# A change to a kernel

A Trainium2 kernel in raw Bass. Each change is traced through the code before it is run; then its result is given, and at the end why.

## The inputs

From the reference program:

~~~python
kernel_name = 'mk_metaformer_d1_conv_nchw256_r2_008c9d'
~~~

The reference program's inputs, by name, type and shape:

~~~text
x: float32 [4, 128, 32, 32]
L0_conv_qkv_cmp_w: float32 [128, 384]
L0_conv_qkv_cmp_b: float32 [384]
L0_conv_qkv_slc_w: float32 [128, 384]
L0_conv_qkv_slc_b: float32 [384]
L0_conv_cmpk_w1: float32 [2048, 256]
L0_conv_cmpk_b1: float32 [256]
L0_conv_cmpk_w2: float32 [256, 128]
L0_conv_cmpk_b2: float32 [128]
L0_conv_cmpv_w1: float32 [2048, 256]
L0_conv_cmpv_b1: float32 [256]
L0_conv_cmpv_w2: float32 [256, 128]
L0_conv_cmpv_b2: float32 [128]
L0_conv_pos_embed: float32 [1, 16, 128]
L0_conv_win_qkv_w: float32 [128, 384]
L0_conv_win_qkv_b: float32 [384]
L0_conv_win_proj_w: float32 [128, 128]
L0_conv_win_proj_b: float32 [128]
L0_conv_win_bias_table: float32 [169, 4]
L0_conv_proj_cmp_w: float32 [128, 128]
L0_conv_proj_cmp_b: float32 [128]
L0_conv_proj_slc_w: float32 [128, 128]
L0_conv_proj_slc_b: float32 [128]
L0_conv_gate_w1: float32 [128, 32]
L0_conv_gate_b1: float32 [32]
L0_conv_gate_w2: float32 [32, 3]
L0_conv_gate_b2: float32 [3]
L0_ffn_Wr: float32 [128, 8]
L0_ffn_br: float32 [8]
L0_ffn_ln_g: float32 [8, 128]
L0_ffn_ln_b: float32 [8, 128]
L0_ffn_W1: float32 [8, 128, 512]
L0_ffn_b1: float32 [8, 512]
L0_ffn_W2: float32 [8, 512, 128]
L0_ffn_b2: float32 [8, 128]
~~~

## The kernel

This version passes the check below. Parts that the changes do not touch are left out, as marked.

~~~python
import concourse.bass as bass
from concourse import mybir
import itertools
from contextlib import ExitStack
F32 = mybir.dt.float32
U32 = mybir.dt.uint32
ALU = mybir.AluOpType
ACT = mybir.ActivationFunctionType
AX = mybir.AxisListType
B, C, H, W = 4, 128, 32, 32
# ... lines 11 to 16 stand in the diff
NPOS = KS * KS
NBH = (H - KS) // 2 + 1
NB = NBH * NBH
M0, M1 = 128, NB - 128
# ... lines 21 to 26 left out
NQ = 4
# ... lines 28 to 40 left out
NRING = 3
PSLOT = 6
O_LAG = 6
# ... lines 44 to 52 left out
NTILE = [2 * len(g) * N // 128 + E - 1 for g in BATCH]
# ... lines 54 to 62 left out
TSTEP = 24
# ... lines 64 to 92 left out
ROW_GB, ROW_BR = ROW_STEP + TSTEP, ROW_STEP + TSTEP + 3
ROW_BASE1 = ROW_BR + E
NROW = ROW_BASE1 + E
def psum_plan():
    plan, uses = {}, [0] * 8
    def put(bank, name):
        plan[name] = (bank, uses[bank])
        uses[bank] += 1
    def around(banks):
        turn = itertools.cycle(banks)
        def fill(*names):
            for name in names:
                put(next(turn), name)
        return fill
    def scores(s, t, b):
        for k in range(2):
            put(2 * (t % 2) + k, f"S{s}{t}{'ab'[k]}@{b}")
    def turned(s, t, b):
        for k in range(2):
            put(4 + k, f"T{s}{t}{'ab'[k]}@{b}")
# ... lines 113 to 124 stand in the diff
                scores("c", t + 1, b)
            extra(*compressed_extras(b, t))
            if t >= NT + 1:
                put(0, f"SW{t - NT - 1}@{b}")
        extra = around((4, 5, 6, 7))
        if h < B:
            put(3, f"mk@{h}")
# ... lines 132 to 195 left out
    return ([f"fh{k}"] if 0 <= k - H_LAG < NALL else []) + [f"fx{k}"]
def compressed_extras(b, t):
# ... lines 198 to 207 stand in the diff
        names += [f"{n}@{prev}" for n in before_it.get(t, ())]
        names += [f"{n}@{b}" for n in late_head.get(t, ())]
    return names + [f"{n}@{b}" for n in own.get(t, ())]
# ... lines 211 to 220 left out
def build(nc, x, wqkv_c, wqkv_s, wqkv_w, w1k, w1v, w2k, w2v, gate_w1, gate_w2, projs, wr, fw1, fw2, fb1,
          fgb, fb2, bias_tab, cols_d, rows_d, ident_d, bias_d, before_d, pad_d, xs_d, z_d, t_d, out):
    plan, fills = psum_plan()
    with ExitStack() as ctx:
# ... lines 225 to 231 left out
        w1_sb = sb("w1_sb", [128, E * WPK])
# ... lines 233 to 238 left out
        gw2_sb = sb("gw2_sb", [128, NQ * 3])
# ... lines 240 to 242 left out
        before = sb("before", [128, 128])
# ... lines 244 to 246 left out
        rows = sb("rows", [128, NROW])
# ... lines 248 to 250 left out
        def col(name, p0=0, p1=128):
            return cols[p0:p1, COL[name]:COL[name] + 1]
        x_sb = sb("x_sb", [128, N])
# ... lines 254 to 270 left out
        hk = sb("hk", [128, 2, NB])
        hv = sb("hv", [128, 2, NB])
        r_gh = sb("r_gh", [128, N])
        gh = r_gh
# ... lines 275 to 277 left out
        b1k = sb("b1k", [128, 2])
# ... lines 279 to 287 left out
        PT = R[:, 0:2 * HEADS * PSLOT * 128].rearrange("p (a h n) -> p a h n", a=2, h=HEADS)
# ... lines 289 to 304 left out
        g_cmp, g_win = wx_room[:, 0:N], wx_room[:, N:2 * N]
# ... lines 306 to 339 left out
        mv = sb("mv", [128, NT, 2])
# ... lines 341 to 345 left out
        ge = sb("ge", [128, NT, 3])
# ... lines 347 to 378 left out
        w2_in, win_in, tail_in, ffn_in = sem("w2_in"), sem("win_in"), sem("tail_in"), sem("ffn_in")
# ... lines 380 to 384 left out
        xwin_ready = sem("xwin_ready")
# ... lines 386 to 394 left out
        xt_ready, xn_ready = sem("xt_ready"), sem("xn_ready")
# ... lines 396 to 409 left out
        def bank(name):
            k = plan[name][0]
            return ps[:, 512 * k:512 * k + 512]
        def filled(name):
            k, n = plan[name]
            return bank_full[k], n + 1
        def copied(name):
            k, n = plan[name]
            return bank_read[k], n + 2
        def full_sem(name):
            return bank_full[plan[name][0]]
        def read_sem(name):
            return bank_read[plan[name][0]]
# ... lines 423 to 439 left out
        def _(sp):
            sp.dma_start(x_sb[:, :], x[0, :, :]).then_inc(x_in, 16)
            sp.dma_start(ident[:, :], ident_d).then_inc(const_in, 16)
            sp.dma_start(cols[:, :], cols_d).then_inc(const_in, 16)
            sp.dma_start(rows[:, :], rows_d[0, :].partition_broadcast(128)).then_inc(const_in, 16)
# ... lines 445 to 451 left out
            sp.dma_start(w1k_sb, w1k.rearrange("(c s) n -> c s n", s=NPOS)).then_inc(wk_in, 16)
            sp.dma_start(w1v_sb, w1v.rearrange("(c s) n -> c s n", s=NPOS)).then_inc(wv_in, 16)
# ... lines 454 to 464 left out
            sp.dma_start(x_sb[:, :], x[1, :, :]).then_inc(x_in, 16)
            for b in range(B):
                if b + 2 < B:
                    sp.wait_ge(*filled(f"xt1@{b + 1}"))
                    sp.dma_start(x_sb[:, :], x[b + 2, :, :]).then_inc(x_in, 16)
# ... lines 470 to 472 left out
                for i in range(SEL_SP):
                    idx = sp.value_load(topc[0:1, i:i + 1], min_val=0, max_val=NBLK - 1)
# ... lines 475 to 481 stand in the diff
                                     fw2[:, C * c:C * c + C, :].rearrange("e p n -> p e n")).then_inc(ffn_in, 16)
                    sp.dma_start(fw_sb[:, :, O_B1:O_B1 + HC], fb1).then_inc(ffn_in, 16)
# ... lines 484 to 540 left out
        def _(pool):
# ... lines 542 to 545 left out
            gp.memset(gw2_sb[:, :], 0.0).then_inc(zeroed, 1)
# ... lines 547 to 549 left out
            for q in range(NQ):
                pool.dma_start(gw2_sb[GH * q:GH * q + GH, 3 * q:3 * q + 3], gate_w2).then_inc(win_in, 16)
# ... lines 552 to 555 left out
            def second_inverse_root(k, b):
                inverse_root(k)
                pool.wait_ge(rstd_ready, k + 1)
                gp.tensor_tensor(var2[:, 0, :], rstd[:, :], mv[:, :, 1], ALU.mult).then_inc(rstd2_step, 1)
# ... lines 560 to 562 left out
                gp.tensor_scalar(var2[:, 0, :], var2[:, 1, :], EPS_T, None, ALU.add).then_inc(rstd2_step, 1)
# ... lines 564 to 666 left out
        def _(act):
            sc = nc.scalar
            def copy_out(name, dst, src=None, bias=None, scale=1.0):
# ... lines 670 to 675 left out
                ins.then_inc(read_sem(name), 1)
            def image_by_tokens(h, i):
                copy_out(f"xt{i}@{h}", x_tok[h % 2][:, 4 * i:4 * i + 4, :].rearrange("p t c -> p (t c)"))
# ... lines 679 to 686 left out
            def router_input(b, i):
                copy_out(f"tt{i}@{b}", xtT[:, 512 * i:512 * i + 512])
            def window_queries(b, i):
                dst, n = wparts(qwT, i)
                copy_out(f"qw{i}@{b}", dst, bank(f"qw{i}@{b}")[:, 0:n], bias=col("bq_w"))
            def window_values(b, g):
# ... lines 693 to 699 left out
                last.then_inc(read_sem(name), 1)
            def window_keys(h, i):
                name = f"kw{i}@{h}"
                act.wait_ge(*filled(name))
                for k, (mask, bias) in enumerate((("even", "bk_we"), ("odd", "bk_wo"))):
                    dst, n = wparts(kbdw[:, k, :], i)
                    last = sc.activation(dst, bank(name)[:, 0:n], ACT.Identity, bias=col(bias), scale=col(mask))
                last.then_inc(read_sem(name), 1)
            def key_blocks(h):
                name = f"k2@{h}"
                act.wait_ge(*filled(name))
                act.wait_ge(zeroed, 5)
# ... lines 712 to 722 stand in the diff
                    last = sc.activation(hk[:, a, :], hk[:, a, :], ACT.Gelu, bias=b1k[:, a:a + 1])
                last.then_inc(hk_ready, 1)
            def gate_hidden(h):
                name = f"gh@{h}"
# ... lines 727 to 733 stand in the diff
                for h in range(HEADS):
                    name = f"S{s}{t}{'ab'[h // 2]}@{b}"
                    total = Z[:, t % NRING, h:h + 1] if s == "c" else Zs[:, t, h:h + 1]
                    last = sc.activation(Pb[t % NRING][:, h, 0:m], bank(name)[:, (h % 2) * m:(h % 2) * m + m], ACT.Exp,
                                         bias=nmx[:, t % NRING, h:h + 1], accum_out=total)
                    if h % 2:
                        last.then_inc(read_sem(name), 1)
            def second_chunk(b, s, t, m1):
                name = f"T{s}{t}b@{b}"
                act.wait_ge(*filled(name))
                dst = PT[0:m1, 1, :, 128 * (t % PSLOT):128 * (t % PSLOT) + 128]
                src = bank(name)[0:m1, :].rearrange("p (h n) -> p h n", h=HEADS)
                if s == "c":
                    sc.activation(dst, src, ACT.Copy, accum_out=impacc[0:m1, 1, t:t + 1]).then_inc(read_sem(name), 1)
                else:
                    sc.activation(dst, src, ACT.Copy).then_inc(read_sem(name), 1)
            def second_pay(b):
                act.wait_ge(xn_ready, b + 1)
                sc.activation(pay[:, 1, :, 0:C], pay[:, 0, :, 0:C], ACT.Copy).then_inc(pay2_ready, 1)
            def second_weight(b):
                act.wait_ge(ldif_ready, b + 1)
                sc.activation(ldif[:, 1, :], ldif[:, 0, :], ACT.Exp).then_inc(lexp_ready, 1)
            def opening():
# ... lines 757 to 763 left out
                for i in range(2):
                    queries(f"qc{i}@0", qT, i, 0)
# ... lines 766 to 775 stand in the diff
            def gates_by_rows(b):
                name = f"gb@{b}"
# ... lines 778 to 780 left out
            def compressed_tiles(b):
                h, prev = b + 1, b - 1
                for t in range(NT + F_LAG):
                    if t < NT:
                        exps(b, "c", t, NB)
                    if 0 <= t - C_LAG < NT:
                        second_chunk(b, "c", t - C_LAG, M1)
# ... lines 788 to 795 stand in the diff
                        for i in range(2):
                            router_input(prev, i)
                    if t == 3:
                        if h < B:
                            for i in range(2):
                                image_by_tokens(h, i)
                        if prev >= 0:
                            second_pay(prev)
# ... lines 804 to 813 stand in the diff
                            for i in range(2):
# ... lines 815 to 829 stand in the diff
                    if t == 10:
                        window_values(b, 2)
                        window_values(b, 3)
                        gates_by_channels(b, "gw", g_win)
            def window_stage(b):
                h = b + 1
                for g in range(NGRP + OW_LAG):
# ... lines 837 to 841 left out
                    if 0 <= g - PW_LAG < NGRP:
                        for p in pairs_of(g - PW_LAG):
# ... lines 844 to 846 left out
                            sc.activation(ptw[0:WTOK, p % 4, :, 0:np_],
                                          bank(name)[0:WTOK, :].rearrange("p (h n) -> p h n", h=HEADS)[:, :, 0:np_],
                                          ACT.Copy).then_inc(read_sem(name), 1)
                if h < B:
                    copy_out(f"mk@{h}", hk[:, :, :].rearrange("p a m -> p (a m)"), bank(f"mk@{h}")[:, 0:2 * NB])
            def selected_tiles(b):
                h = b + 1
                for t in range(NT + F_LAG):
# ... lines 855 to 860 left out
                    if t == O_LAG:
# ... lines 862 to 868 stand in the diff
                    if t == NT + 1 and h < B:
# ... lines 870 to 888 left out
            def expert_step(k):
# ... lines 890 to 897 left out
                for c in range(HC):
                    last = sc.activation(hT(n)[:, 128 * c:128 * c + 128], bank(f"fh{k}")[:, C * c:C * c + C], ACT.Gelu,
                                         bias=wx(n)[:, O_B1 + c:O_B1 + c + 1])
                last.then_inc(read_sem(f"fh{k}"), 1)
# ... lines 902 to 930 left out
        def _(dve):
# ... lines 932 to 950 left out
            def row_variances(eps):
# ... lines 952 to 955 left out
                ve.tensor_scalar(vpe[:, :], mv[:, :, 1], eps, None, ALU.add).then_inc(var_ready, 1)
# ... lines 957 to 963 left out
            def window_keys(h, i):
                name = f"kw{i}@{h}"
                dve.wait_ge(*filled(name))
                for k, mask in enumerate(("even", "odd")):
# ... lines 968 to 980 stand in the diff
            def gates(h):
                dve.wait_ge(gate_exp_ready, h + 1)
                link(ve.tensor_scalar(ge[:, :, :], ge[:, :, :], 1.0, None, ALU.add))
                ve.reciprocal(gtok[:, :, :], ge[:, :, :]).then_inc(gates_ready, 1)
                dve.wait_ge(gates_ready, h + 1)
# ... lines 986 to 993 left out
            def branch_output(b, s, i):
                name, scale = f"O{s}{i}@{b}", f"{'gc' if s == 'c' else 'zs'}{i}@{b}"
                dst, by = (ocT, g_cmp) if s == "c" else (osT, z_slc)
                dve.wait_ge(*copied(scale))
                dve.wait_ge(*filled(name))
                ve.tensor_tensor(dst[:, 512 * i:512 * i + 512], bank(name), by[:, 512 * i:512 * i + 512], ALU.mult)\
                  .then_inc(read_sem(name), 1)
# ... lines 1001 to 1015 left out
            def first_chunk(b, s, t):
                name = f"T{s}{t}a@{b}"
                dve.wait_ge(*filled(name))
                dst = PT[:, 0, :, 128 * (t % PSLOT):128 * (t % PSLOT) + 128]
                src = bank(name).rearrange("p (h n) -> p h n", h=HEADS)
                if s == "c":
                    ve.tensor_scalar(dst, src, 1.0, None, ALU.mult, ALU.add,
                                     accum_out=impacc[:, 0, t:t + 1]).then_inc(read_sem(name), 1)
                else:
                    ve.tensor_copy(dst, src).then_inc(read_sem(name), 1)
            def window_scores(b, g):
# ... lines 1027 to 1030 left out
                ve.scalar_tensor_tensor(
# ... lines 1032 to 1034 left out
                    op0=ALU.mult, op1=ALU.add).then_inc(read_sem(f"SW{g}@{b}"), 1)
# ... lines 1036 to 1046 left out
            def window_outputs(b, q):
# ... lines 1048 to 1057 left out
                last.then_inc(read_sem(name), 1)
            def top_blocks(b):
                name = f"imp@{b}"
                dve.wait_ge(*filled(name))
                ve.tensor_copy(imprun[0:1, 0, :], bank(name)[0:1, 0:NB]).then_inc(read_sem(name), 1)
# ... lines 1063 to 1097 left out
            def selected_values(b):
                flip(b, 1, "bv_s")
                ve.scalar_tensor_tensor(
                    out=vselT[:, :].rearrange("p (k i) -> p k i", i=NPOS), in0=kflip[:, :, 1, :],
                    scalar=col("m1"), in1=khalf[:, :, :], op0=ALU.mult, op1=ALU.add).then_inc(vselT_ready, 1)
            def image_half(b, j):
# ... lines 1104 to 1107 left out
                ve.tensor_tensor(t_tok[:, q, :].rearrange("p t c -> p (t c)"), bank(name),
                                 x_tok[b % 2][:, q, :].rearrange("p t c -> p (t c)"), ALU.add)\
                  .then_inc(read_sem(name), 1)
                dve.wait_ge(*copied(name))
                row_sums(t_tok, range(HT * j, HT * j + HT), t_ready if j and b + 1 < B else None)
            def router_logits(b):
                name = f"rt@{b}"
                dve.wait_ge(*filled(name))
                ve.tensor_tensor(lg[:, :, :], bank(name)[:, 0:NT * E].rearrange("p (t e) -> p t e", e=E),
                                 rows[:, ROW_BR:ROW_BR + E].unsqueeze(1).to_broadcast([128, NT, E]), ALU.add)\
                  .then_inc(read_sem(name), 1)
# ... lines 1119 to 1137 left out
            def router_counts(b):
# ... lines 1139 to 1147 left out
                ve.tensor_scalar(dest[:, :], dest[:, :], float(N), None, ALU.add).then_inc(dest_ready, 1)
            def ranks(b):
# ... lines 1150 to 1159 left out
                last.then_inc(read_sem(name), 1)
# ... lines 1161 to 1167 left out
            def payload(b):
                dve.wait_ge(xt_ready, b * 2 + 2)
# ... lines 1170 to 1175 left out
            def opening():
                for i in range(2):
                    dve.wait_ge(*copied(f"xt{i}@0"))
# ... lines 1179 to 1181 left out
                for i in range(2):
                    name = f"vc{i}@0"
                    dve.wait_ge(*filled(name))
                    ve.tensor_scalar(vcT[:, 16 * i:16 * i + 16, :].rearrange("p r c -> p (r c)"), bank(name),
                                     col("bv_c"), None, ALU.add).then_inc(read_sem(name), 1)
                window_keys(0, 0)
                window_keys(0, 2)
                dve.wait_ge(*filled("pb"))
                ve.tensor_copy(pos_rows, bank("pb")[:, 0:2 * C]).then_inc(read_sem("pb"), 1)
# ... lines 1191 to 1198 stand in the diff
                    if t < NT:
                        maxima(b, "c", t, NB)
                    if 1 <= t <= NT:
                        divide(b, t - 1)
                    if 0 <= t - C_LAG < NT:
# ... lines 1204 to 1216 stand in the diff
                            dve.wait_ge(*copied(f"xt{i}@{h}"))
                        row_sums(x_tok[h % 2])
# ... lines 1219 to 1222 left out
                    if t == 5 and h < B:
                        if prev >= 0:
                            dve.wait_ge(*filled(f"tt1@{prev}"))
# ... lines 1226 to 1231 stand in the diff
                        branch_output(b, "c", 0)
                    if t == 7 and prev >= 0:
# ... lines 1234 to 1240 left out
            def window_stage(b):
# ... lines 1242 to 1244 left out
                ve.tensor_reduce(impcol[0:M1, 1:2], impacc[0:M1, 1, :], AX.X, ALU.add).then_inc(impcol_ready, 1)
# ... lines 1246 to 1290 left out
            def step(ins):
# ... lines 1292 to 1305 left out
            def table_columns(q):
# ... lines 1307 to 1315 left out
                ve.tensor_tensor(tab[0:m, 1:2], tabf[0:m, 1:2], first, ALU.add).then_inc(tab_columns, 1)
            def table_rows(q):
                m, at_ = NTILE[q], NTILE[0] * q
# ... lines 1319 to 1323 left out
            def expert_step(k):
# ... lines 1325 to 1337 left out
                last.then_inc(read_sem(name), 1)
# ... lines 1339 to 1344 left out
            def result(b, halves):
                k = b % 2
                total = zz[k][0]
                for j in halves:
# ... lines 1349 to 1352 left out
                    ve.tensor_tensor(total[:, q], total[:, q], zz[k][1][:, q], ALU.add).then_inc(sum_half, 1)
                    dve.wait_ge(sum_half, 2 * b + j + 1)
                    ve.tensor_tensor(total[:, q], total[:, q], t_all[b][:, q], ALU.add).then_inc(sum_ready, 1)
# ... lines 1356 to 1403 left out
        def _(pe):
            mm, tr = nc.tensor.matmul, nc.tensor.transpose
            claimed = [0] * 8
            def claim(name):
                k, n = plan[name]
                assert n == claimed[k], (name, n, claimed[k])
                claimed[k] += 1
                pe.wait_ge(bank_read[k], n + 1)
            def transposes(name, srcs, k, m):
                claim(name)
                for j, src in enumerate(srcs):
                    last = tr(bank(name)[0:m, k * j:k * j + k], src, ident[0:k, 0:k])
                last.then_inc(full_sem(name), 1)
            def project(name, weights, rhs, n):
                claim(name)
# ... lines 1419 to 1428 stand in the diff
                    transposes(f"xh{i}@{h}", [xhat_tok[:, 4 * i + j, :] for j in range(4)], 128, 128)
            def block_projection(h, name, k):
# ... lines 1431 to 1433 left out
            def slc_queries(h):
                for i in range(2):
                    project(f"qs{i}@{h}", qkvs_sb[:, 0:C], pixels(i), 512)
            def gate_hidden(h):
# ... lines 1438 to 1442 left out
                last.then_inc(full_sem(name), 1)
            def window_projection(b, name, k, i):
                w0, nw = WPARTS[i]
                project(f"{name}{i}@{b}", qkvw_sb[:, C * k:C * k + C], xwin[:, w0:w0 + nw, 0:WTOK], nw * WTOK)
            def window_values(b, g):
# ... lines 1448 to 1453 left out
                last.then_inc(full_sem(name), 1)
            def key_layer(h, steps_):
                for step in steps_:
                    a, s = divmod(step, NPOS)
                    if step == 0:
                        for i in range(2):
                            pe.wait_ge(*copied(f"kc{i}@{h}"))
                        claim(f"mk@{h}")
                    r, c = divmod(s, KS)
                    last = mm(bank(f"mk@{h}")[:, NB * a:NB * a + NB], w1k_sb[:, s, C * a:C * a + C],
                              kcT[:, r:r + 2 * NBH - 1:2, c:c + 2 * NBH - 1:2],
                              start=(s == 0), stop=(s == NPOS - 1))
                    if step == 2 * NPOS - 1:
                        last.then_inc(full_sem(f"mk@{h}"), 1)
# ... lines 1468 to 1483 stand in the diff
                else:
                    pe.wait_ge(*copied(f"mk@{h}"))
                name = f"k2@{h}"
                claim(name)
# ... lines 1488 to 1503 stand in the diff
                        last = mm(bank(name)[0:m, C * i:C * i + C], hv[:, a, M0 * i:M0 * i + m], w2v_sb[:, a, :],
                                  start=(a == 0), stop=(a == 1))
                last.then_inc(full_sem(name), 1)
            def scores(b, s, t, m):
                q = qT if s == "c" else qTs
                for k in range(2):
# ... lines 1510 to 1512 left out
                    mm(bank(name)[:, 0:2 * m], q[p0:p0 + 64, 128 * t:128 * t + 128],
                       kbd[p0:p0 + 64, :, 0:m], start=True, stop=True).then_inc(full_sem(name), 1)
            def first_scores(h):
                pe.wait_ge(*copied(f"qc1@{h}"))
                pe.wait_ge(*copied(f"k2@{h}"))
# ... lines 1518 to 1526 left out
            def branch_output(b, s, i, chunks):
# ... lines 1528 to 1539 left out
                last.then_inc(full_sem(name), 1)
            def window_scores(b, g):
# ... lines 1542 to 1545 left out
                for i, p in enumerate(pairs_of(g)):
                    for j, w in enumerate(windows_of(p)):
                        for k in range(2):
# ... lines 1549 to 1552 left out
                            if i == len(pairs_of(g)) - 1 and j == len(windows_of(p)) - 1:
                                last.then_inc(wscore_half if k else full_sem(f"SW{g}@{b}"), 1)
            def window_turns(b, q):
                pe.wait_ge(wprob_ready, b * NGRP + q + 1)
                for i, p in enumerate(pairs_of(q)):
# ... lines 1558 to 1565 left out
                    last.then_inc(full_sem(name), 1)
            def window_outputs(b, q):
# ... lines 1568 to 1577 left out
                last.then_inc(full_sem(name), 1)
            def gates_by_channels(b, which, i):
                pe.wait_ge(gates_ready, b + 1)
                for j in range(2):
                    transposes(f"{which}{j}@{b}", [gtok[:, HT * j + t, i:i + 1].to_broadcast([128, 128]) for t in range(HT)], 128, 128)
# ... lines 1583 to 1587 left out
            def two_branches_by_tokens(b, j):
                if j == 0:
                    pe.wait_ge(*copied(f"gb@{b}"))
# ... lines 1591 to 1595 left out
                for t in range(HT):
                    for i, src in ((0, ocT), (2, owT)):
                        mm(bank(f"pj{j}@{b}")[:, C * t:C * t + C], src[:, 128 * (HT * j + t):128 * (HT * j + t) + 128],
                           proj_sb[:, i, :], start=False, stop=False)
            def third_branch_by_tokens(b, j):
                pe.wait_ge(*copied(f"Os{j}@{b}"))
                for t in range(HT):
# ... lines 1603 to 1612 stand in the diff
                name = f"rt@{b}"
                claim(name)
                pe.nop(nofuse=True)
                for t in range(NT):
                    last = mm(bank(name)[:, E * t:E * t + E], xtT[:, 128 * t:128 * t + 128], wr_sb[:, :],
                              start=True, stop=True)
                last.then_inc(full_sem(name), 1)
            def ranks(b):
                pe.wait_ge(picks_ready, b + 1)
                name = f"rk@{b}"
                claim(name)
                mm(bank(name)[:, 0:NT * E], before[:, :], picks[:, :, :], start=True, stop=False)
                last = mm(bank(name)[:, 0:NT * E], ones[:, :], cum[:, 0:NT, :], start=False, stop=True)
                if last_of_batch(b):
# ... lines 1627 to 1633 stand in the diff
                block_projection(0, "vc", 2)
                block_projection(0, "qc", 0)
                pe.wait_ge(win_in, 16 * (1 + NQ))
                gate_hidden(0)
                pe.wait_ge(xwin_ready, 1)
                for i in range(len(WPARTS)):
                    window_projection(0, "kw", 1, i)
# ... lines 1641 to 1647 left out
                last.then_inc(full_sem("pb"), 1)
                key_layer(0, range(2 * NPOS))
                pe.wait_ge(*copied("pb"))
                claim("pc")
                for a in range(2):
                    last = mm(bank("pc")[:, a:a + 1], pos_rows[:, C * a:C * a + C], col("quads"),
# ... lines 1654 to 1663 stand in the diff
                h, prev = b + 1, b - 1
                for t in range(NT + F_LAG):
                    if 0 <= t - T_LAG < NT:
                        turned_probabilities(b, "c", t - T_LAG, (M0, M1))
                    if t + 1 < NT:
                        scores(b, "c", t + 1, NB)
# ... lines 1670 to 1710 stand in the diff
                        if prev >= 0:
                            ranks(prev)
                    if t == 10:
                        window_values(b, 2)
                        window_values(b, 3)
                        gates_by_channels(b, "gw", 2)
                    if t >= NT + 1:
                        if t == NT + 1:
                            for i in range(len(WPARTS)):
                                pe.wait_ge(*copied(f"qw{i}@{b}"))
                                pe.wait_ge(*copied(f"kw{i}@{b}"))
                            pe.nop(nofuse=True)
                        window_scores(b, t - NT - 1)
            def window_stage(b):
# ... lines 1725 to 1731 left out
                mm(bank(name)[0:1, M0:NB], impcol[0:M1, 1:2], ident[0:M1, 0:M1], start=True, stop=True)\
                    .then_inc(full_sem(name), 1)
                branch_output(b, "c", 1, (M0, M1))
                for g in range(W_EARLY, NGRP + OW_LAG):
# ... lines 1736 to 1751 left out
                    if g == SEL_STEP:
# ... lines 1753 to 1760 left out
                        last.then_inc(full_sem(name), 1)
            def selected_tiles(b):
                h = b + 1
                for t in range(NT + F_LAG):
                    if 0 <= t - T_LAG < NT:
                        turned_probabilities(b, "s", t - T_LAG, (128, 128))
# ... lines 1767 to 1773 stand in the diff
                    if t == O_LAG + 1:
                        pe.wait_ge(*copied(f"vt@{b}"))
                        pe.nop(nofuse=True)
                        branch_output(b, "s", 0, (128, 128))
                    if t == O_LAG:
# ... lines 1779 to 1799 left out
            def table_rows(q):
# ... lines 1801 to 1806 left out
                last.then_inc(full_sem(f"tb{q}"), 1)
            def expert_step(k):
                n = k - H_LAG
                if 0 <= n < NALL:
# ... lines 1811 to 1817 left out
                    last.then_inc(full_sem(f"fh{k}"), 1)
# ... lines 1819 to 1836 left out
                last.then_inc(full_sem(name), 1)
# ... lines 1838 to 1841 left out
            def last_seam_and_experts(b):
                two_branches_by_tokens(b, 1)
                branch_output(b, "s", 1, (128, 128))
                expert_step(STEP_OS)
# ... lines 1846 to 1852 stand in the diff
                        ranks(b)
# ... lines 1854 to 1870 left out
def kernel(**inputs):
# ... lines 1872 to 1876 left out
    def put(name, v):
        v = v.reshape(-1)
        cols[:v.size, COL[name]] = v
# ... lines 1880 to 1883 left out
    for s, k in (("c", "cmp"), ("s", "slc"), ("w", "win")):
        bias = p[f"qkv_{k}_b" if s != "w" else "win_qkv_b"]
# ... lines 1886 to 1901 left out
    put("gate_b1", np.tile(p["gate_b1"], NQ))
# ... lines 1903 to 1912 left out
    rows = np.zeros((1, NROW), np.float32)
# ... lines 1914 to 1920 left out
    biases = np.zeros((HT, 3, HT, C), np.float32)
# ... lines 1922 to 1950 left out
~~~

## The check

Each version is built for the chip and then run in the instruction-level simulator with its race detector on. The run must end, and the outputs must be finite and agree with the reference within bounds. A version can fail by a data race, a semaphore race, a deadlock, NaN or inf, wrong values, a read of memory that it has not written, or a refusal by the build. The simulator fills memory that was never written with NaN and refuses most reads of bytes that still belong to an earlier tile. The race detector takes semaphore waits and drains, with what follows from them, as order. Queue order serves between TensorE's matmuls and transposes, except in the row-tile case below; on another engine it does not order a compute instruction's write after an earlier compute instruction's read, whatever the distance. It also counts as data races, when nothing orders them, two engines on one PSUM bank and 32-partition quadrant, reads included; two matmuls from different row tiles of one tiling mode into one bank and quadrant; and two Pool instructions in which different Q7 cores both read or both write the same 16 partitions, the cores being counted from each operand's start partition. A wait on an engine's compute instruction covers its earlier compute instructions. Most reads of SBUF or PSUM bytes last written under another tensor's name are refused, padding included.

## Change 1, to the kernel above

~~~diff
--- before.py
+++ after.py
@@ -11,6 +11,7 @@
 N = H * W
 NT = N // 128
 HT = NT // 2
+MW_SLOTS = 4
 HEADS, HD = 4, 32
 SCALE = HD ** -0.5
 KS = 4
@@ -113,12 +114,16 @@
     late = around((6, 0, 1, 2, 3, 7, 4, 5))
     every = around(range(8))
     every(*(f"{n}@0" for n in ("xt0", "xt1", "xh0", "xh1", "kc0", "kc1", "vc0", "vc1", "qc0", "qc1", "gh",
-                               "kw0", "kw1", "kw2")), "pb", "mk@0", "pc", "mv@0", "k2@0", "gv@0")
+                               "kw0", "kw1", "kw2")), "pb", "mk@0", "pc", "mv@0", "k2@0")
     scores("c", 0, 0)
     for b in range(B):
         h = b + 1
-        extra = around((6, 7))
+        put(6, f"mw@{b}")
         for t in range(NT + F_LAG):
+            if t == 0:
+                extra = around((7,))
+            if t == MW_SLOTS:
+                extra = around((7, 6))
             if 0 <= t - T_LAG < NT:
                 turned("c", t - T_LAG, b)
             if t + 1 < NT:
@@ -198,10 +203,10 @@
     h, prev = b + 1, b - 1
     following = {3: ("xt0", "xt1"), 6: ("xh0", "xh1"), 8: ("kc0", "kc1"), 9: ("vc0", "vc1")}
     before_it = {2: ("tt0", "tt1"), 3: ("rt",), 9: ("rk",)}
-    late_head = {0: ("gv", "kw0"), 1: ("kw1",), 4: ("kw2",)}
-    own = {1: ("vw0",), 4: ("gc0", "gc1"), 5: ("qs0", "qs1", "qw0"), 6: ("qw1",), 7: ("vw1", "qw2"),
-           8: ("gb",), 10: ("vw2", "vw3", "gw0", "gw1")}
-    names = [f"Oc0@{b}"] if t == O_LAG + 1 else []
+    late_head = {0: ("kw0",), 1: ("kw1",), 4: ("kw2",)}
+    own = {1: ("vw0",), 4: ("qs0", "qs1"), 5: ("gv", "qw0"), 6: ("gc0", "gc1"), 7: ("vw1", "qw1"),
+           8: ("gb", "qw2"), 10: ("vw2", "vw3", "gw0", "gw1")}
+    names = [f"Oc0@{b}"] if t == O_LAG + 1 else [f"gg@{b}"] if t == 0 else []
     if h < B:
         names += [f"{n}@{h}" for n in following.get(t, ())]
     if prev >= 0:
@@ -475,7 +480,7 @@
                     sp.dma_start(xg[:, i, :], xblk[:, bass.ds(idx, 1), :].rearrange("p a s -> p (a s)")).then_inc(xg_in, 16)
                 if b + 2 == B:
                     sp.wait_ge(*copied(f"mk@{b + 1}"))
-                    sp.wait_ge(*copied(f"mv@{b + 1}"))
+                    sp.wait_ge(*copied(f"mw@{b + 1}"))
                     sp.dma_start(fw_sb[:, :, 0:HF], fw1.rearrange("e p n -> p e n")).then_inc(ffn_in, 16)
                     for c in range(HC):
                         sp.dma_start(fw_sb[:, :, W1X + C * c:W1X + C * c + C],
@@ -712,11 +717,16 @@
                 for k, (mask, bias) in enumerate((("even", "b2ke"), ("odd", "b2ko"))):
                     last = sc.activation(kbd[:, k, 0:NB], bank(name)[:, 0:NB], ACT.Identity, bias=col(bias), scale=col(mask))
                 last.then_inc(read_sem(name), 1)
-            def hidden_from_bank(name, dst, biases):
+            def hidden_keys_from_bank(h):
+                name = f"mk@{h}"
                 act.wait_ge(*filled(name))
                 for a in range(2):
-                    last = sc.activation(dst[:, a, :], bank(name)[:, NB * a:NB * a + NB], ACT.Gelu, bias=biases[a])
+                    last = sc.activation(hk[:, a, :], bank(name)[:, NB * a:NB * a + NB], ACT.Gelu, bias=b1k[:, a:a + 1])
                 last.then_inc(read_sem(name), 1)
+            def hidden_values(h, a):
+                name = f"{('mv', 'mw')[a]}@{h}"
+                act.wait_ge(*filled(name))
+                sc.activation(hv[:, a, :], bank(name)[:, 0:NB], ACT.Gelu, bias=col(f"b1v{a}")).then_inc(read_sem(name), 1)
             def hidden_keys_in_place(h):
                 act.wait_ge(*copied(f"mk@{h}"))
                 for a in range(2):
@@ -727,7 +737,7 @@
                 act.wait_ge(*filled(name))
                 sc.activation(gh[:, 0:QTOK], bank(name)[:, 0:QTOK], ACT.Gelu, bias=col("gate_b1")).then_inc(read_sem(name), 1)
             def gate_exp(h):
-                act.wait_ge(*copied(f"gv@{h}"))
+                act.wait_ge(*copied(f"gg@{h}"))
                 sc.activation(ge[:, :, :], ge[:, :, :], ACT.Exp, scale=-1.0).then_inc(gate_exp_ready, 1)
             def exps(b, s, t, m):
                 act.wait_ge(max_ready, b * 2 * NT + (NT if s == "s" else 0) + t + 1)
@@ -766,10 +776,9 @@
                 gate_hidden(0)
                 window_keys(0, 1)
                 act.wait_ge(*copied("pc"))
-                hidden_from_bank("mk@0", hk, [b1k[:, a:a + 1] for a in range(2)])
-                hidden_from_bank("mv@0", hv, [col(f"b1v{a}") for a in range(2)])
+                hidden_keys_from_bank(0)
+                hidden_values(0, 0)
                 key_blocks(0)
-                gate_exp(0)
             def gates_by_channels(b, which, dst):
                 for i in range(2):
                     copy_out(f"{which}{i}@{b}", dst[:, 512 * i:512 * i + 512])
@@ -788,8 +797,8 @@
                     if t == 0 and prev >= 0:
                         window_keys(b, 0)
                     if t == 1:
+                        gate_exp(b)
                         if prev >= 0:
-                            gate_exp(b)
                             window_keys(b, 1)
                         window_values(b, 0)
                     if t == 2 and prev >= 0:
@@ -804,10 +813,10 @@
                     if t == 4:
                         if prev >= 0:
                             window_keys(b, 2)
-                        gates_by_channels(b, "gc", g_cmp)
-                    if t == 5:
+                        hidden_values(b, 1)
                         for i in range(2):
                             queries(f"qs{i}@{b}", qTs, i, 1)
+                    if t == 5:
                         window_queries(b, 0)
                     if t == 6:
                         if h < B:
@@ -815,15 +824,16 @@
                                 pixels(h, i)
                         if prev >= 0:
                             second_weight(prev)
-                        window_queries(b, 1)
+                        gates_by_channels(b, "gc", g_cmp)
                     if t == 7:
                         window_values(b, 1)
-                        window_queries(b, 2)
+                        window_queries(b, 1)
                     if t == 8:
                         if h < B:
                             for i in range(2):
                                 block_keys(h, i)
                         gates_by_rows(b)
+                        window_queries(b, 2)
                     if t == 9 and h < B:
                         for i in range(2):
                             block_values(h, i)
@@ -862,7 +872,7 @@
                         selected_scales(b, 0)
                     if t == NT and h < B:
                         hidden_keys_in_place(h)
-                        hidden_from_bank(f"mv@{h}", hv, [col(f"b1v{a}") for a in range(2)])
+                        hidden_values(h, 0)
                         gate_hidden(h)
                     if t == NT + 1:
                         selected_scales(b, 1)
@@ -968,13 +978,17 @@
                     dst, n = wparts(kbdw[:, k, :], i)
                     last = ve.tensor_scalar(dst, bank(name)[:, 0:n], col("bk_w"), col(mask), ALU.add, ALU.mult)
                 last.then_inc(read_sem(name), 1)
-            def compressed_values_and_gates(h):
+            def gate_logits(h):
+                name = f"gg@{h}"
+                dve.wait_ge(*filled(name))
+                for j in range(NT // NQ):
+                    at_ = 3 * NQ * j
+                    last = ve.tensor_tensor(ge[:, j:NT:NT // NQ, :], bank(name)[:, at_:at_ + 3 * NQ].rearrange("p (q g) -> p q g", g=3),
+                                            rows[:, ROW_GB:ROW_GB + 3].unsqueeze(1).to_broadcast([128, NQ, 3]), ALU.add)
+                last.then_inc(read_sem(name), 1)
+            def compressed_values(h):
                 name = f"gv@{h}"
                 dve.wait_ge(*filled(name))
-                for j in range(NT // NQ):
-                    at_ = 2 * C + 3 * NQ * j
-                    ve.tensor_tensor(ge[:, j:NT:NT // NQ, :], bank(name)[:, at_:at_ + 3 * NQ].rearrange("p (q g) -> p q g", g=3),
-                                     rows[:, ROW_GB:ROW_GB + 3].unsqueeze(1).to_broadcast([128, NQ, 3]), ALU.add)
                 ve.tensor_tensor(v_sb[:, 0, :], bank(name)[:, 0:C], rows[:, ROW_B2V:ROW_B2V + C], ALU.add)
                 ve.tensor_tensor(v_sb[0:M1, 1, :], bank(name)[0:M1, C:2 * C], rows[0:M1, ROW_B2V:ROW_B2V + C],
                                  ALU.add).then_inc(read_sem(name), 1)
@@ -1191,8 +1205,6 @@
                 dve.wait_ge(*filled("pc"))
                 ve.tensor_tensor(b1k[:, :], bank("pc")[:, 0:2], cols[:, COL["b1k0"]:COL["b1k0"] + 2], ALU.add)\
                   .then_inc(read_sem("pc"), 1)
-                compressed_values_and_gates(0)
-                gates(0)
             def compressed_tiles(b):
                 h, prev = b + 1, b - 1
                 for t in range(NT + F_LAG):
@@ -1204,13 +1216,14 @@
                         first_chunk(b, "c", t - C_LAG)
                     if t == 0 and prev >= 0:
                         row_variances(EPS_T)
-                        compressed_values_and_gates(b)
                     if t == 1 and prev >= 0:
                         dve.wait_ge(*filled(f"xh1@{b}"))
                         normalised(2 * prev + 2, t_tok, xt_tok, xt_ready)
                     if t == 2 and prev >= 0:
                         payload(prev)
-                    if t == 3 and prev >= 0:
+                    if t == 0:
+                        gate_logits(b)
+                    if t == 3:
                         gates(b)
                     if t == 3 and h < B:
                         for i in range(2):
@@ -1226,6 +1239,8 @@
                         normalised(2 * b + 1, x_tok[h % 2], xhat_tok, xhat_tok_ready)
                     if t == 5 and prev >= 0:
                         router_maxima(prev)
+                    if t == 5:
+                        compressed_values(b)
                     if t == 6 and prev >= 0:
                         router_choices(prev)
                     if t == O_LAG + 1:
@@ -1419,10 +1434,9 @@
                 mm(bank(name)[:, 0:n], weights, rhs, start=True, stop=True).then_inc(full_sem(name), 1)
             def pixels(i):
                 return xhatT[:, 16 * i:16 * i + 16, :]
-            def image_by_tokens(h):
+            def image_by_tokens(h, i):
                 pe.wait_ge(x_in, h * 16 + 16)
-                for i in range(2):
-                    transposes(f"xt{i}@{h}", [x_sb[:, 512 * i + 128 * j:512 * i + 128 * j + 128] for j in range(4)], 128, 128)
+                transposes(f"xt{i}@{h}", [x_sb[:, 512 * i + 128 * j:512 * i + 128 * j + 128] for j in range(4)], 128, 128)
             def normalised_image(h):
                 for i in range(2):
                     pe.wait_ge(xhat_tok_ready, h * 2 + i + 1)
@@ -1468,16 +1482,21 @@
             def value_layer(h, steps_):
                 for step in steps_:
                     a, s = divmod(step, NPOS)
+                    name = f"{('mv', 'mw')[a]}@{h}"
                     if step == 0:
                         for i in range(2):
                             pe.wait_ge(*copied(f"vc{i}@{h}"))
-                        claim(f"mv@{h}")
+                    if s == 0:
+                        claim(name)
                     r, c = divmod(s, KS)
-                    last = mm(bank(f"mv@{h}")[:, NB * a:NB * a + NB],
+                    last = mm(bank(name)[:, 0:NB],
                               w1v_sb[:, s, C * a:C * a + C], vcT[:, r:r + 2 * NBH - 1:2, c:c + 2 * NBH - 1:2],
                               start=(s == 0), stop=(s == NPOS - 1))
-                    if step == 2 * NPOS - 1:
-                        last.then_inc(full_sem(f"mv@{h}"), 1)
+                    if s == NPOS - 1:
+                        last.then_inc(full_sem(name), 1)
+            def value_part(h, t, j):
+                at_ = NPOS + NPOS // MW_SLOTS * t + NPOS // MW_SLOTS // 2 * j
+                value_layer(h, range(at_, at_ + NPOS // MW_SLOTS // 2))
             def compressed_keys(h):
                 if h > 0:
                     pe.wait_ge(hk_ready, h)
@@ -1488,16 +1507,21 @@
                 for a in range(2):
                     last = mm(bank(name)[:, 0:NB], w2k_sb[:, a, :], hk[:, a, :], start=(a == 0), stop=(a == 1))
                 last.then_inc(full_sem(name), 1)
-            def compressed_values_and_gates(h):
-                name = f"gv@{h}"
+            def gate_logits(h):
+                name = f"gg@{h}"
                 pe.wait_ge(*copied(f"gh@{h}"))
                 claim(name)
                 pe.nop(nofuse=True)
                 for j in range(NT // NQ):
-                    at_ = 2 * C + 3 * NQ * j
-                    mm(bank(name)[:, at_:at_ + 3 * NQ], gh[:, 128 * j:128 * j + 128], gw2_sb[:, :],
-                       start=True, stop=True)
+                    at_ = 3 * NQ * j
+                    last = mm(bank(name)[:, at_:at_ + 3 * NQ], gh[:, 128 * j:128 * j + 128], gw2_sb[:, :],
+                              start=True, stop=True)
+                last.then_inc(full_sem(name), 1)
+            def compressed_values(h):
+                name = f"gv@{h}"
                 pe.wait_ge(*copied(f"mv@{h}"))
+                pe.wait_ge(*copied(f"mw@{h}"))
+                claim(name)
                 pe.nop(nofuse=True)
                 for i, m in enumerate((M0, M1)):
                     for a in range(2):
@@ -1603,10 +1627,9 @@
                     last = mm(bank(f"pj{j}@{b}")[:, C * t:C * t + C], osT[:, 128 * (HT * j + t):128 * (HT * j + t) + 128],
                               proj_sb[:, 1, :], start=False, stop=(t == HT - 1))
                 last.then_inc(full_sem(f"pj{j}@{b}"), 1)
-            def router_input(b):
-                for i in range(2):
-                    pe.wait_ge(xt_ready, b * 2 + i + 1)
-                    transposes(f"tt{i}@{b}", [xt_tok[:, 4 * i + j, :] for j in range(4)], 128, 128)
+            def router_input(b, i):
+                pe.wait_ge(xt_ready, b * 2 + i + 1)
+                transposes(f"tt{i}@{b}", [xt_tok[:, 4 * i + j, :] for j in range(4)], 128, 128)
             def router_logits(b):
                 for i in range(2):
                     pe.wait_ge(*copied(f"tt{i}@{b}"))
@@ -1627,7 +1650,8 @@
                     last = mm(bank(name)[:, NT * E:NT * E + E], ones[:, :], cum[:, NT, :], start=True, stop=True)
                 last.then_inc(full_sem(name), 1)
             def opening():
-                image_by_tokens(0)
+                for i in range(2):
+                    image_by_tokens(0, i)
                 normalised_image(0)
                 pe.wait_ge(proj_in, 32)
                 block_projection(0, "kc", 1)
@@ -1654,10 +1678,9 @@
                               start=True, stop=True)
                 last.then_inc(full_sem("pc"), 1)
                 pe.wait_ge(wv_in, 16)
-                value_layer(0, range(2 * NPOS))
+                value_layer(0, range(NPOS))
                 pe.wait_ge(w2_in, 32)
                 compressed_keys(0)
-                compressed_values_and_gates(0)
                 pe.wait_ge(tail_in, 80)
                 first_scores(0)
             def compressed_tiles(b):
@@ -1670,41 +1693,52 @@
                     if t == O_LAG + 1:
                         pe.wait_ge(*copied(f"gv@{b}"))
                         branch_output(b, "c", 0, (M0, M1))
-                    if t == 0 and prev >= 0:
-                        compressed_values_and_gates(b)
-                        pe.wait_ge(xwin_ready, b + 1)
-                        window_projection(b, "kw", 1, 0)
+                    if t == 0:
+                        gate_logits(b)
+                        value_part(b, t, 0)
+                        if prev >= 0:
+                            pe.wait_ge(xwin_ready, b + 1)
+                            window_projection(b, "kw", 1, 0)
+                        value_part(b, t, 1)
                     if t == 1:
                         if prev >= 0:
                             window_projection(b, "kw", 1, 1)
+                        value_part(b, t, 0)
+                        value_part(b, t, 1)
                         window_values(b, 0)
-                    if t == 2 and prev >= 0:
-                        router_input(prev)
+                    if t == 2:
+                        for i in range(2):
+                            if prev >= 0:
+                                router_input(prev, i)
+                            value_part(b, t, i)
                     if t == 3:
-                        if h < B:
-                            image_by_tokens(h)
+                        for i in range(2):
+                            if h < B:
+                                image_by_tokens(h, i)
+                            value_part(b, t, i)
                         if prev >= 0:
                             router_logits(prev)
                     if t == 4:
                         if prev >= 0:
                             window_projection(b, "kw", 1, 2)
-                        gates_by_channels(b, "gc", 0)
+                        slc_queries(b)
                     if t == 5:
-                        slc_queries(b)
+                        compressed_values(b)
                         window_projection(b, "qw", 0, 0)
                     if t == 6:
                         if h < B:
                             for i in range(2):
                                 pe.wait_ge(*copied(f"qs{i}@{b}"))
                             normalised_image(h)
-                        window_projection(b, "qw", 0, 1)
+                        gates_by_channels(b, "gc", 0)
                     if t == 7:
                         window_values(b, 1)
-                        window_projection(b, "qw", 0, 2)
+                        window_projection(b, "qw", 0, 1)
                     if t == 8:
                         if h < B:
                             block_projection(h, "kc", 1)
                         gates_by_rows(b)
+                        window_projection(b, "qw", 0, 2)
                     if t == 9:
                         if h < B:
                             block_projection(h, "vc", 2)
@@ -1767,7 +1801,7 @@
                     if t + 1 < NT:
                         scores(b, "s", t + 1, 256)
                     if t < NT and h < B:
-                        value_layer(h, range(4 * t, 4 * t + 4))
+                        value_layer(h, range(2 * t, 2 * t + 2))
                     if t == T_LAG - 1:
                         pe.wait_ge(vselT_ready, b + 1)
                         transposes(f"vt@{b}", [vselT[:, 128 * a:128 * a + 128] for a in range(2)], 128, 128)
@@ -1846,7 +1880,8 @@
                 third_branch_by_tokens(b, 1)
                 for k in range(STEP_OS + 1, NSTEP):
                     if k == STEP_TT:
-                        router_input(b)
+                        for i in range(2):
+                            router_input(b, i)
                     if k == STEP_RT:
                         router_logits(b)
                     if k == STEP_RK:
~~~

### Trace

1. The hunks in order:
 - Constant `MW_SLOTS = 4`.
 - Plan: opening name `gv@0` removed, `mw@b` put on bank 6, extras on bank 7 for t=0..3 and on (7, 6) from t=4.
 - Extras tables: `gg` at 0, `qs` at 4, `gv` at 5, `gc` at 6, `qw1` at 7, `qw2` at 8.
 - SP: the wait before the `fw_sb` load becomes `mw@b+1`.
 - ACT: hidden keys, then `hidden_values(h, a)` into `hv[:, a, :]`. `gate_exp` waits on `gg`. Opening, t=1, 4..8 and the selected stage at NT are reordered.
 - DVE: `gate_logits` (ge) at t=0, `gates` at t=3, `compressed_values` (v_sb) at t=5. The opening calls go.
 - PE: per-half image transposes, a split value layer, `value_part`, `gate_logits`, `compressed_values`, reordered tiles, and `range(2 * t, 2 * t + 2)` in the selected stage.

2. Opening banks. The 19 names cycle from 0: gh 2, kw0 3, kw1 4, kw2 5, pb 6, mk@0 7, pc 0, mv@0 1, k2@0 2. Sc0a needs `pc` read and Sc0b needs `mv@0` read. ACT runs `hidden_values(0, 0)` before `key_blocks(0)`. PE completes `value_layer(0, range(NPOS))`, whose step 15 meets `s == NPOS - 1` and increments mv@0's full semaphore. Bank 1 is released.

3. Are all 32 value steps run once? The first half is 0..15 at h=0. For later images it is 2t, 2t+1 for t=0..7, also 0..15. `at_` is 16 + 4t + 2j: t=0 gives 16,17 then 18,19; t=2 gives 24..27; t=3 gives 28..31. Step 16 has s=0, so it claims mw with start=True. Step 31 increments its full semaphore. Each half claims its own name and writes columns 0:NB, and step 16's start comes after step 15 has stopped the first half's group, so neither start flag clears bits that the other half still needs.

4. Does the claim order equal the plan, as the `claim` assertion demands? At b=1:
 - t=0: gg, kw0 on bank 7, with mw claimed on 6 before any other extra there.
 - t=1: kw1, vw0. t=2: tt0, tt1. t=3: xt0, xt1, rt.
 - t=4: kw2 (7), qs0 (6), qs1 (7). t=5: gv (6), qw0 (7).
 - t=6: xh0 (6), xh1 (7), gc0 (6), gc1 (7).
 - t=7: Oc0 (6), vw1 (7), qw1 (6).
 - t=8: kc0, kc1, gb, qw2. t=9: vc0, vc1, rk. t=10: vw2, vw3, gw0, gw1.
 The PE calls come in that order. At b=0 the late-head and before_it names drop out, and `prev >= 0` guards their PE calls. At b=3 the following names drop out under `h < B`. Scores use banks 0..3 and turns use 4, 5, so mw stays alone on 6 through t=3.

5. Can four slots on a single bank 7 deadlock? kw0 waits for gg's read. DVE `gate_logits` at t=0 follows `maxima(b, "c", 0, NB)`, whose scores are already issued. vw0 waits for ACT's kw1, behind `gate_exp(b)`, which waits on that same gg read. tt1 waits for ACT's copy of tt0 at t=2. ACT's exps(2) needs scores 2, issued at PE t=1. rt waits for ACT's xt1 at t=3, which needs scores 3 from PE t=2. kw2 waits for DVE's rt read. The exact tile of that call is left out, but `router_maxima(prev)` at t=5 consumes it; if it stands in tile 4, the scores 4 and the turn 2 that DVE needs first are issued by PE before kw2. No cycle shows.

6. Can qs on bank 6 wait for something behind it? It needs mw's read. ACT does `hidden_values(b, 1)` at t=4 before `queries`. exps(4) needs scores 4 from PE t=3, and mw itself was filled at PE t=3. gv at t=5 waits for qs0's read on ACT. xh0 at t=6 waits for gv's read at DVE t=5. qw1 at t=7 waits for Oc0's read. DVE reads Oc0 after `copied(scale)` for gc0, and ACT copies gc0 at t=6. This closes.

7. Who orders ge? DVE's new write at t=0 follows the previous reciprocal, after which `dve.wait_ge(gates_ready, h + 1)` stood. ACT's exp waits for copied gg, and the read increment sits on the last of the two adds. `gates(b)` waits for `gate_exp_ready` b+1. gtok is read by PE at t=6 after `gates_ready`. Two adds of 12 columns cover all NT*3 = 24 values. `rows` and `gw2_sb` have their waits in the opening or in elided lines, and no such wait is removed.

8. hv: half 0 is written after mv@h is filled. That follows gv@b on PE, and the Trainium skill's TensorE page says matmuls complete in program order, so the old read is over. Half 1 is written after mw@b is filled, likewise after gv@(b-1). PE `compressed_values` waits for both mv and mw copied, so both halves are present at t=5. The ACT-written operands are ordered by a semaphore.

9. v_sb: DVE writes at t=5 after gv@b is filled, hence after PE's previous output matmuls. The reader at t=7 waits for copied gv. The read increment is on the second add and covers the first. DVE's `bank(name)[0:M1, C:2 * C]` matches the matmul's i=1 region.

10. vcT now lives longer, and mw@b reads it in t=0..3. The next `block_values(h, i)` runs on ACT at t=9 after vc@h is filled, later than mw@b on PE. The first read at step 16 is ordered by the vc waits at step 0 on the same engine. Whether vcT shares a room with a buffer written at t=0..3 stands in left-out lines.

11. gh is read at t=0 for b=0, later than before. The printed overwrite is `gate_hidden(h)`, behind its own full semaphore, which follows gg@b on PE. g_cmp is written later (t=6), and its reader waits on gc.

12. qTs is written a tile earlier, at t=4. qs@b is filled after the previous selected scores and after router_logits at PE t=3. `normalised_image` still waits for `copied(f"qs{i}@{b}")` before xhatT changes.

13. SP at b=2 waits for mw@3, read by ACT in compressed tile 4 of image 3. w1v's last read is the mw@3 matmul, so this wait protects the weights that `fw_sb` overwrites. Could SP be needed before then? x[3] was loaded at b=1, and the block fetches for b=2 precede this wait. The next printed need is the fetches of image 3's selected blocks, which come after tile 4. Lines 484 on are left out, and nothing printed in tiles 0..4 of image 3 waits on them.

14. The window stage needs qw2. ACT copies it at t=8, and PE's `pe.wait_ge(*copied(f"qw{i}@{b}"))` at t=9 covers it.

15. Weighed: no printed line gives a fault. The riskiest new access is the late vcT read by mw together with the `fw_sb` overwrite of w1v. It is closed by vc@h's fill for the one and by `sp.wait_ge(*copied(f"mw@{b + 1}"))` for the other. The residual risk is a shared room for vcT or an SP dependency in left-out lines. The forecast is a pass.

Verdict before the run: it passes the check (chance of passing: 80 in 100).

### Result

The version passed the check. It also gave the right result on a Trainium2 chip.

## Why change 1 passed

A near version failed with a data race:

~~~text
RaceCondition: Single-core race (core 0)
READ(w1_sb) without proper synchronization with prior op WRITE(w1_sb) that updates ffn_in to 16, but this READ only waited on ffn_in >= 0. The prior op is SDMA packets on HWDGE queue of SP (qSPDynamicHW) engines 0,1,2,3,4,5,6,7,8,9,10,11,12,13,14,15 (#50 on engine 0).
Prior Instruction I-479 :  SP DMACopy wait:S[bank_read6]>=58 out=[dt.float32@w1_sb_set:[[8240, 128], [1030, 8], [1, 512]]] in=[dt.float32@fw1_set:[[512, 128], [65536, 8], [1, 512]]] queue=qSPDynamicHW mode=Copy oob_is_err=True cce_op=AluOpType.bypass single_packet=False ant_dge_precooked=True  update:S[ffn_in]+=16
[cut]
~~~

From that version to this one:

~~~diff
--- before.py
+++ after.py
@@ -481,5 +481,5 @@
                 if b + 2 == B:
                     sp.wait_ge(*copied(f"mk@{b + 1}"))
-                    sp.wait_ge(*copied(f"mv@{b + 1}"))
+                    sp.wait_ge(*copied(f"mw@{b + 1}"))
                     sp.dma_start(fw_sb[:, :, 0:HF], fw1.rearrange("e p n -> p e n")).then_inc(ffn_in, 16)
                     for c in range(HC):
~~~

The change moves the second half of the value layer across a stage. The kernel before the change ran all 32 steps for image 3 in the selected tiles of image 2, so `sp.wait_ge(*copied(f"mv@{b + 1}"))` covered every read of the value weights. Now `value_layer(h, range(2 * t, 2 * t + 2))` runs only steps 0 to 15 there. Steps 16 to 31 read `w1v_sb` in tiles 0 to 3 of image 3, through `value_part`.

At b=2 SP loads the expert weights through `fw_sb`, and the message shows that this write lands in `w1_sb`. In this version `sp.wait_ge(*copied(f"mw@{b + 1}"))` holds it. ACT frees mw@3 only after its fill, and that fill is signalled by step 31, the last `w1v_sb` read. TensorE matmuls complete in order (the Trainium skill's TensorE page), so this covers the earlier reads.

The near version waited for mv@3, which ACT frees at `t == NT` of the previous stage. Its message names I-479, the `fw1` load waiting on `S[bank_read6]>=58`, against a READ of `w1_sb` that waited only on `ffn_in >= 0`. The reader's id is cut; likely it is a matmul of steps 16 to 31. The deciding rule, from the check, is that a semaphore wait or drain must order a DMA write against such a read.

The trace in hindsight. Step 13 decided it: it names the mw@3 wait as what protects the weights that `fw_sb` overwrites, which the near version's race confirms. The definitions of `fw_sb` and `w1v_sb` are not printed; the message supplies the overlap of the `fw_sb` write with `w1_sb`, and that `w1v_sb` lies there too is inferred from the READ of `w1_sb` and from the one wait that cures it. Steps 5, 7, 10 and 13 lean on left-out lines: the tile of the `rt` read, the wait for `rows`, a possible shared room for `vcT`, and SP's later work. The pass settles these doubts for the simulator, and the correct chip run shows no wrong result there.

To carry over. When part of a layer's matmuls moves to a later stage, find every DMA that reuses their weight room and check that its wait covers the last moved read, as the change from mv to mw does here.
